# A change to a kernel

A Trainium2 kernel in Tile for eight cores. Each change is traced through the code before it is run; then its result is given, and at the end why.

## The inputs

From the reference program:

~~~python
kernel_name = 'mk_macaron_d1_jaxref_r8_19b785'
_drawn_inputs = setup_float32
def setup_float32(seed: int=0):
    np.random.seed(seed)
    _w = jnp.asarray
    def _L0_attn_setup():
        import jax, jax.numpy as jnp
        from jax import lax
        import numpy as np
        D_MODEL, D_INNER, D_STATE, D_CONV, DT_RANK = (128, 256, 16, 4, 64)
        B, L = (2, 128)
        key = jax.random.key(0)
        ks = jax.random.split(key, 10)
        s = lambda *sh: 1.0 / np.sqrt(sh[0])
        return {'x': jax.random.normal(ks[0], (B, L, D_MODEL), jnp.float32), 'W_in': jax.random.normal(ks[1], (D_MODEL, 2 * D_INNER), jnp.float32) * s(D_MODEL), 'conv_w': jax.random.normal(ks[2], (D_INNER, D_CONV), jnp.float32) * s(D_CONV), 'conv_b': jax.random.normal(ks[3], (D_INNER,), jnp.float32) * 0.1, 'W_x': jax.random.normal(ks[4], (D_INNER, DT_RANK + 2 * D_STATE), jnp.float32) * s(D_INNER), 'W_dt': jax.random.normal(ks[5], (DT_RANK, D_INNER), jnp.float32) * s(DT_RANK), 'b_dt': jax.random.uniform(ks[6], (D_INNER,), jnp.float32, -4.0, -2.0), 'A_log': jnp.log(jnp.broadcast_to(jnp.arange(1, D_STATE + 1, dtype=jnp.float32), (D_INNER, D_STATE))), 'D_param': jnp.ones((D_INNER,), jnp.float32), 'W_out': jax.random.normal(ks[7], (D_INNER, D_MODEL), jnp.float32) * s(D_INNER)}
    _L0_attn_in = _L0_attn_setup()
    def _L0_ffn_setup():
        import jax, jax.numpy as jnp
        import numpy as np
        B, S, H = (2, 128, 128)
        E, F = (8, 512)
        GATE_TEMP = 0.1
        key = jax.random.key(0)
        ks = jax.random.split(key, 6)
        s_h = 1.0 / np.sqrt(H)
        s_f = 1.0 / np.sqrt(F)
        return {'hidden_states': jax.random.normal(ks[0], (B, S, H), dtype=jnp.float32), 'w_router': jax.random.normal(ks[1], (H, E), dtype=jnp.float32) * s_h, 'w_gating': jax.random.normal(ks[2], (H, E), dtype=jnp.float32) * s_h, 'w_gate': jax.random.normal(ks[3], (E, H, F), dtype=jnp.float32) * s_h, 'w_up': jax.random.normal(ks[4], (E, H, F), dtype=jnp.float32) * s_h, 'w_down': jax.random.normal(ks[5], (E, F, H), dtype=jnp.float32) * s_f}
    _L0_ffn_in = _L0_ffn_setup()
    _d = {'L0_attn_x': _L0_attn_in['x'], 'L0_attn_W_in': _L0_attn_in['W_in'], 'L0_attn_conv_w': _L0_attn_in['conv_w'], 'L0_attn_conv_b': _L0_attn_in['conv_b'], 'L0_attn_W_x': _L0_attn_in['W_x'], 'L0_attn_W_dt': _L0_attn_in['W_dt'], 'L0_attn_b_dt': _L0_attn_in['b_dt'], 'L0_attn_A_log': _L0_attn_in['A_log'], 'L0_attn_D_param': _L0_attn_in['D_param'], 'L0_attn_W_out': _L0_attn_in['W_out'], 'L0_ffn_w_router': _L0_ffn_in['w_router'], 'L0_ffn_w_gating': _L0_ffn_in['w_gating'], 'L0_ffn_w_gate': _L0_ffn_in['w_gate'], 'L0_ffn_w_up': _L0_ffn_in['w_up'], 'L0_ffn_w_down': _L0_ffn_in['w_down']}
    _x0 = _d['L0_attn_x']
    _d['L0_attn_x'] = jax.random.normal(jax.random.fold_in(jax.random.key(0), 1), (4, 1024, 128), dtype=_x0.dtype)
    del _x0
    return _d
def setup_float32(seed=0):
    import zlib
    import numpy as np
    out = dict(_drawn_inputs(seed))
    spreads = {'L0_attn_D_param': (1.0, 0.2)}
    factors = {}
    for name, (base, spread) in spreads.items():
        noise = np.random.default_rng([zlib.crc32(name.encode()), seed]).standard_normal(out[name].shape)
        drawn = base * np.exp(spread * noise) if base else spread * noise
        out[name] = jnp.asarray(drawn.astype(out[name].dtype))
    for name, factor in factors.items():
        out[name] = (out[name] * factor).astype(out[name].dtype)
    return out
def setup_inputs():
    return {k: jnp.asarray(v).astype(jnp.bfloat16) for k, v in setup_float32(0).items()}
~~~

## The kernel

This version passes the check below.

~~~python
import functools
import math
import concourse.bass as bass
import concourse.tile as tile
from concourse import mybir
from concourse.libnrt import (
    TRN2_NUM_CORES_PER_NODE,
    PhysicalAddress,
    get_dma_mask_from_physical,
    logical_to_physical_core_id,
)
BF = mybir.dt.bfloat16
F32 = mybir.dt.float32
AF = mybir.ActivationFunctionType
OP = mybir.AluOpType
AX = mybir.AxisListType
ET = mybir.EngineType
NODE = TRN2_NUM_CORES_PER_NODE
NE, H, F, DI, NS = 8, 128, 512, 256, 16
NCH = 2
RAW = 2
TC = 512
TO = 256
BOTH = ("core_a", "core_b")
def input_shard_spec():
    return {
        "L0_attn_x": (BOTH, None, None),
        "L0_attn_W_dt": (None, "hbm"),
        "L0_attn_b_dt": ("hbm",),
        "L0_attn_A_log": ("hbm", None),
        "L0_attn_D_param": ("hbm",),
    }
@functools.cache
def _phys(base, r, node_id_4):
    return logical_to_physical_core_id(base + r, node_id_4, trn_type="TRN2")
def _route(arm, to_rank, skip=0, count=16):
    base = arm.logical - arm.logical % 8
    dst = _phys(base, to_rank, arm.node_id_4)
    full = get_dma_mask_from_physical(int(arm) % NODE, dst)
    eng = [e for e in range(16) if full >> e & 1 and not skip >> e & 1][:count]
    assert len(eng) == count, (eng, count)
    mask = sum(1 << e for e in eng)
    return PhysicalAddress.from_phys(dst), mask
def _transfer(arm, to_rank, src, dst, sem, skip=0, count=8):
    pa, mask = _route(arm, to_rank, skip, count)
    return bass.RemoteDMATransfer(
        dma_engine_mask=mask,
        srcs=[src],
        dsts=[bass.Dst(dst, rid=pa.rid, pnc=pa.pnc, write_sem=sem.sem)],
        alu_op=bass.HOSTGEN_ALU_COPY,
    ), mask
def kernel(tc: tile.TileContext, ins: dict, outs: list) -> None:
    nc = tc.nc
    out = outs[0]
    I = {k.replace("L0_attn_", "").replace("L0_ffn_", ""): v for k, v in ins.items()}
    from contextlib import ExitStack
    with ExitStack() as es:
        P1 = es.enter_context(tc.sbuf_pool(name="const", bufs=1))
        W2 = es.enter_context(tc.sbuf_pool(name="work", bufs=2))
        W3 = es.enter_context(tc.sbuf_pool(name="work3", bufs=3))
        WA = es.enter_context(tc.sbuf_pool(name="decay", bufs=6))
        W4 = es.enter_context(tc.sbuf_pool(name="work4", bufs=4))
        WD = es.enter_context(tc.sbuf_pool(name="diags", bufs=7))
        PS = es.enter_context(tc.psum_pool(name="ps", bufs=2))
        PS1 = es.enter_context(tc.psum_pool(name="ps1", bufs=1))
        XN = [P1.tile([128, 16 + TC], BF, name=f"XN{c}") for c in range(NCH)]
        Y = [P1.tile([128, 2, TO], BF, name=f"Y{c}") for c in range(NCH)]
        G = [P1.tile([128, 8, 2 * H], BF, name=f"G{c}") for c in range(NCH)]
        for c in range(NCH):
            nc.gpsimd.memset(XN[c][:, 0:16], 0.0)
            nc.vector.memset(G[c][:].rearrange("p r f -> p (r f)").bitcast(F32), 0.0)
        cc = es.enter_context(
            tc.collective(
                replica_groups=[list(range(8))],
                shared_outs=[*(t[:] for t in XN), *(t[:] for t in Y), *(t[:] for t in G)],
                sems=3 * NCH,
            )
        )
        sem_x, sem_y, sem_g = cc.sems[0:NCH], cc.sems[NCH:2 * NCH], cc.sems[2 * NCH:3 * NCH]
        es.enter_context(tc.manual_schedule(engines={ET.Activation, ET.Pool, ET.PE}))
        pid = nc.sync.partition_id()
        hb = nc.sync.snap(pid % 2)
        xin = P1.tile([128, NCH, 2 * H], BF, name="xin")
        xv = I["x"][:, :, :].rearrange("b (c h p j) d -> (b h) p c (j d)", c=NCH, h=2, p=128, j=2)
        nc.sync.dma_start(out=xin[:], in_=xv[bass.ds(hb, 1), :, :, :].rearrange("h p c f -> p (h c) f"))
        wr = P1.tile([128, 2, NE], BF, name="wr")
        nc.scalar.dma_start(out=wr[:, 0, :], in_=I["w_router"][:, :])
        nc.scalar.dma_start(out=wr[:, 1, :], in_=I["w_gating"][:, :])
        wg = P1.tile([128, NE, F], BF, name="wg")
        wu = P1.tile([128, NE, F], BF, name="wu")
        wd = P1.tile([128, NE, 4, H], BF, name="wd")
        for e0, e1 in ((0, 1), (1, 2), (2, 4), (4, 8)):
            nc.sync.dma_start(out=wg[:, e0:e1, :], in_=I["w_gate"][e0:e1, :, :].rearrange("e h f -> h e f"))
            nc.sync.dma_start(out=wu[:, e0:e1, :], in_=I["w_up"][e0:e1, :, :].rearrange("e h f -> h e f"))
            nc.scalar.dma_start(
                out=wd[:, e0:e1].rearrange("p e c h -> p e (c h)"),
                in_=I["w_down"][e0:e1, :, :].rearrange("e (p c) h -> p e (c h)", c=4),
            )
        ohb = nc.sync.snap(1 - hb)
        win = P1.tile([128, 3, 128], BF, name="win")
        wiv = I["W_in"][:, :].rearrange("h (q d) -> q h d", d=128)
        cwv = I["conv_w"][:, :].rearrange("(q d) k -> q (d k)", q=2)
        cwb = P1.tile([128, 2, 128, 4], BF, name="cwb")
        cb = P1.tile([1, 2, 128], BF, name="cb")
        cbc = P1.tile([128, 2], BF, name="cbc")
        cbv = I["conv_b"][:].rearrange("(q d) -> q d", q=2)
        wx = P1.tile([128, 2, 96], BF, name="wx")
        wxv = I["W_x"][:, :].rearrange("(q d) c -> q d c", q=2)
        for i, r in ((0, hb), (1, ohb)):
            nc.sync.dma_start(out=win[:, i, :], in_=wiv[bass.ds(r, 1), :, :].rearrange("q h d -> h (q d)"))
            nc.sync.dma_start(
                out=cwb[:, i].rearrange("p d k -> p (d k)"),
                in_=cwv[bass.ds(r, 1), :].rearrange("q f -> (q f)").partition_broadcast(128),
            )
            nc.sync.dma_start(out=cb[:, i, :], in_=cbv[bass.ds(r, 1), :])
            nc.sync.dma_start(out=cbc[:, i:i + 1], in_=cbv[bass.ds(r, 1), :].rearrange("q d -> d q"))
            nc.sync.dma_start(out=wx[:, i, :], in_=wxv[bass.ds(r, 1), :, :].rearrange("q d c -> d (q c)"))
        nc.sync.dma_start(
            out=win[:, 2, :], in_=wiv[bass.ds(nc.sync.snap(hb + 2), 1), :, :].rearrange("q h d -> h (q d)")
        )
        wdt = P1.tile([64, 128], BF, name="wdt")
        nc.sync.dma_start(out=wdt[:], in_=I["W_dt"][:, :])
        bdt = P1.tile([128, 1], BF, name="bdt")
        nc.sync.dma_start(out=bdt[:], in_=I["b_dt"][:].rearrange("(d o) -> d o", o=1))
        alog = P1.tile([128, NS], BF, name="alog")
        nc.sync.dma_start(out=alog[:], in_=I["A_log"][:, :])
        dpb = P1.tile([128, 1], BF, name="dpb")
        nc.sync.dma_start(out=dpb[:], in_=I["D_param"][:].rearrange("(d o) -> d o", o=1))
        wo = P1.tile([128, 2, H], BF, name="wo")
        nc.sync.dma_start(out=wo[:], in_=I["W_out"][:, :].rearrange("(s d) h -> d s h", s=2))
        mhalf = P1.tile([128, 4], F32, name="mhalf")
        nc.gpsimd.memset(mhalf[:], -0.5)
        ident = P1.tile([128, 128], BF, name="ident")
        nc.gpsimd.memset(ident[:], 1.0)
        nc.gpsimd.affine_select(
            out=ident[:], in_=ident[:], pattern=[[1, 128]], compare_op=OP.is_equal, fill=0.0,
            base=0, channel_multiplier=-1,
        )
        base = P1.tile([128, 2, 2, NE], F32, name="base")
        nc.gpsimd.memset(base[:, :, 0], math.e)
        nc.gpsimd.memset(base[:, :, 1], math.exp(10.0))
        ones = P1.tile([1, TC], BF, name="ones")
        nc.gpsimd.memset(ones[:], 1.0)
        def diag(out, in_, n):
            nc.gpsimd.affine_select(
                out=out, in_=in_.unsqueeze(2).to_broadcast([128, n, 128]),
                pattern=[[0, n], [1, 128]], compare_op=OP.is_equal, fill=0.0, base=0, channel_multiplier=-1,
            )
        def busy(lhs, rhs, n, cols):
            for i in range(n):
                nc.tensor.matmul(warm[:, 0:cols], lhs, rhs, start=True, stop=True)
        warm = PS1.tile([128, TC], F32, name="warm", tag="py")
        busy(ident[:], ident[:].unsqueeze(1).to_broadcast([128, 2, 128]), 22, 256)
        K = {}
        def variance(X):
            st = W2.tile([128, 2, 6], F32, name="st")
            mv = W2.tile([128, 2, 2], F32, name="mv")
            for j in range(2):
                nc.vector.bn_stats(st[:, j], X[:, j])
                nc.vector.bn_aggr(mv[:, j], st[:, j])
            ve = W2.tile([128, 2], F32, name="ve")
            nc.vector.tensor_scalar(ve[:], mv[:, :, 1], 1e-5, None, op0=OP.add)
            return mv, ve
        def normalize(X, stats):
            mv, ve = stats
            rs = W2.tile([128, 2], F32, name="rs")
            nc.gpsimd.tensor_tensor(rs[:], ve[:], mhalf[:, 0:2], op=OP.pow)
            xn = W3.tile([128, 2, H], BF, name="xn")
            for j in range(2):
                nc.vector.tensor_scalar(
                    xn[:, j], X[:, j], mv[:, j, 0:1], rs[:, j:j + 1], op0=OP.subtract, op1=OP.mult
                )
            return xn
        def chain(shape, dt, name):
            if K.get("free"):
                return PS1.tile(shape, dt, name=name, tag="py")
            return PS.tile(shape, dt, name=name, tag="m")
        def transposed(xn):
            pt = chain([128, 2, 128], BF, "pt")
            for j in range(2):
                nc.tensor.transpose(pt[:, j], xn[:, j], ident[:])
            return pt
        def flip(P):
            pt = transposed(P["xn"])
            P["xT"] = W2.tile([128, 2, 128], BF, name="xT")
            nc.vector.tensor_copy(P["xT"][:], pt[:])
        def logits(P):
            xT = P["xT"]
            pl = chain([128, 2, 2, NE], F32, "pl")
            for j in range(2):
                nc.tensor.matmul(pl[:, j], xT[:, j], wr[:], start=True, stop=True)
            mx = W2.tile([128, 2, 2], F32, name="mx")
            nc.vector.tensor_reduce(mx[:], pl[:], axis=AX.X, op=OP.max)
            lg = W2.tile([128, 2, 2, NE], F32, name="lg")
            nc.vector.tensor_tensor(
                lg[:], pl[:], mx[:].unsqueeze(3).to_broadcast([128, 2, 2, NE]), op=OP.subtract
            )
            P["lg"] = lg
        def weigh(P, on_pool=False):
            lg = P["lg"]
            ex = W2.tile([128, 2, 2, NE], F32, name="ex")
            if on_pool:
                nc.gpsimd.tensor_tensor(ex[:], base[:], lg[:], op=OP.pow)
            else:
                nc.scalar.activation(ex[:, :, 0], lg[:, :, 0], AF.Exp)
                nc.scalar.activation(ex[:, :, 1], lg[:, :, 1], AF.Exp, scale=10.0)
            sm = W2.tile([128, 2, 2], F32, name="sm")
            nc.vector.tensor_reduce(sm[:], ex[:], axis=AX.X, op=OP.add)
            pp = W2.tile([128, 2, NE], F32, name="pp")
            nc.vector.tensor_tensor(pp[:], ex[:, :, 0], ex[:, :, 1], op=OP.mult)
            sp = W2.tile([128, 2], F32, name="sp")
            nc.vector.tensor_reduce(sp[:], pp[:], axis=AX.X, op=OP.add)
            ss = W2.tile([128, 2], F32, name="ss")
            nc.vector.tensor_tensor(ss[:], sm[:, :, 0], sm[:, :, 1], op=OP.mult)
            nc.vector.scalar_tensor_tensor(ss[:], ss[:], 1e-9, sp[:], op0=OP.mult, op1=OP.add)
            rc = W2.tile([128, 2], F32, name="rc")
            nc.vector.reciprocal(rc[:], ss[:])
            cw = W2.tile([128, NE, 2], F32, name="cw")
            nc.vector.scalar_tensor_tensor(
                cw[:].rearrange("p e j -> p j e"), pp[:], 0.5, rc[:].unsqueeze(2).to_broadcast([128, 2, NE]),
                op0=OP.mult, op1=OP.mult,
            )
            dc = W2.tile([128, NE - RAW, 2, 128], BF, name="dc")
            for ep in range(RAW // 2, NE // 2):
                diag(
                    dc[:, 2 * ep - RAW:2 * ep + 2 - RAW].rearrange("p e j t -> p (e j) t"),
                    cw[:, 2 * ep:2 * ep + 2].rearrange("p e j -> p (e j)"), 4,
                )
            P["xe"] = W2.tile([128, NE - RAW, TO], BF, name="xe")
            P.update(dc=dc, cw=cw)
        def scale(P, ep):
            pb = PS.tile([128, 2, 2, 128], F32, name="pb", tag="m")
            for k in range(2):
                for j in range(2):
                    nc.tensor.matmul(pb[:, k, j], P["xn"][:, j], P["dc"][:, 2 * ep + k - RAW, j], start=True, stop=True)
            P["pb", ep] = pb
        def scaled(P, ep):
            nc.scalar.copy(
                P["xe"][:, 2 * ep - RAW:2 * ep + 2 - RAW, :], P["pb", ep][:].rearrange("p k j t -> p k (j t)")
            )
        def ffn(P, X, hooks):
            xf = P["xT"][:].rearrange("p j t -> p (j t)")
            P["X"] = X
            hidden = {}
            def down(i):
                e, cp = divmod(i, 2)
                if i == 0:
                    P["both"] = PS1.tile([128, 2, 2, H], F32, name="acc")
                    P["acc"] = P["both"][:, 0]
                    P["raw", 0] = P["both"][:, 1]
                if e == 1 and cp == 0:
                    P["raw", 1] = PS.tile([128, 2, H], F32, name="raw", tag="m")[:]
                to, first, last = (P["raw", e], e, e) if e < RAW else (P["acc"], RAW, NE - 1)
                for k in range(2):
                    c = 2 * cp + k
                    for j in range(2):
                        nc.tensor.matmul(
                            to[:, j], hidden[i][:, k, j * 128:(j + 1) * 128], wd[:, e, c, :],
                            start=(e == first and c == 0 and j == 0), stop=(e == last and c == 3 and j == 1),
                        )
            for i in range(2 * NE):
                e, cp = divmod(i, 2)
                for f in hooks.get(i, ()):
                    f()
                g = PS.tile([128, 2, TO], F32, name="g")
                u = PS.tile([128, 2, TO], F32, name="u")
                for k in range(2):
                    wsl = slice(2 * cp + k, F, 4)
                    nc.tensor.matmul(g[:, k], wg[:, e, wsl], xf, start=True, stop=True)
                for k in range(2):
                    wsl = slice(2 * cp + k, F, 4)
                    nc.tensor.matmul(
                        u[:, k], wu[:, e, wsl], xf if e < RAW else P["xe"][:, e - RAW, :], start=True, stop=True
                    )
                sg = W4.tile([128, 2, TO], BF, name="sg")
                nc.scalar.activation(sg[:], g[:], AF.Silu)
                hh = W4.tile([128, 2, TO], BF, name="hh")
                nc.vector.tensor_tensor(hh[:], u[:], sg[:], op=OP.mult)
                hidden[i] = hh
                if i >= 2:
                    down(i - 2)
                yield
            for i in (2 * NE - 2, 2 * NE - 1):
                down(i)
                yield
        def fold(P, e):
            R = W2.tile([128, 2, H], F32, name="XR")
            for j in range(2):
                nc.vector.scalar_tensor_tensor(
                    R[:, j], P["raw", e][:, j], P["cw"][:, e, j:j + 1], P["X"][:, j], op0=OP.mult, op1=OP.add
                )
            P["X"] = R[:]
        def back(P, R):
            nc.vector.tensor_tensor(R[:], P["acc"], P["X"], op=OP.add)
        def send_x(c, xn2):
            pt = transposed(xn2)
            xs = W2.tile([128, TO], BF, name="xs")
            nc.vector.tensor_copy(xs[:].rearrange("h (p j) -> h j p", j=2), pt[:])
            for arm in tc.SwitchCoreId([ET.Pool]):
                r = arm.logical % 8
                at = 16 + (r % 2) * TO
                t1, m1 = _transfer(arm, r, xs[:], XN[c][:, at:at + TO], sem_x[c])
                t2, m2 = _transfer(arm, r ^ 1, xs[:], XN[c][:, at:at + TO], sem_x[c], skip=m1)
                cc.remote_dma_fused([t1, t2])
        def mamba_setup():
            Aneg = P1.tile([128, NS], F32, name="Aneg")
            af = P1.tile([128, NS], F32, name="af")
            nc.gpsimd.tensor_copy(af[:], alog[:])
            nc.gpsimd.tensor_tensor(Aneg[:], base[:, 0, 0, 0:1].to_broadcast([128, NS]), af[:], op=OP.pow)
            nc.gpsimd.tensor_scalar(Aneg[:], Aneg[:], -1.0, None, op0=OP.mult)
            cbf = P1.tile([128, 2], F32, name="cbf")
            nc.gpsimd.tensor_copy(cbf[:], cbc[:])
            bdtf = P1.tile([128, 1], F32, name="bdtf")
            nc.gpsimd.tensor_copy(bdtf[:], bdt[:])
            diagD = P1.tile([128, 128], BF, name="diagD")
            nc.gpsimd.tensor_tensor(diagD[:], ident[:], dpb[:, 0:1].to_broadcast([128, 128]), op=OP.mult)
            wh = P1.tile([128, 3, 128], BF, name="wh")
            nc.gpsimd.tensor_scalar(wh[:], win[:], 0.5, None, op0=OP.mult)
            cbh = P1.tile([1, 2, 128], BF, name="cbh")
            nc.gpsimd.tensor_scalar(cbh[:], cb[:], 0.5, None, op0=OP.mult)
            wk = P1.tile([128, 2, 4, 128], BF, name="wk")
            for i in range(2):
                for k in range(4):
                    nc.gpsimd.tensor_tensor(wk[:, i, k, :], wh[:, i, :], cwb[:, i, :, k], op=OP.mult)
            K.update(Aneg=Aneg, bdtf=bdtf, diagD=diagD, wh=wh, cbh=cbh, cbf=cbf, wk=wk)
        def dt_weights():
            pw = PS.tile([64, 2, 128], BF, name="pw", tag="m")
            for i in range(2):
                nc.tensor.transpose(pw[:, i], wx[:, i, 0:64], ident[:])
            wxT = P1.tile([64, 2, 128], BF, name="wxT")
            nc.vector.tensor_copy(wxT[:], pw[:])
            pv = PS.tile([128, 2, 128], F32, name="pv", tag="m")
            for i in range(2):
                nc.tensor.matmul(pv[:, i], wxT[:, i], wdt[:], start=True, stop=True)
            wc = P1.tile([128, 2, 128], BF, name="wc")
            nc.vector.tensor_copy(wc[:], pv[:])
            K.update(wc=wc)
        def silu2(out, p, by_tanh, bias=0.0):
            if by_tanh:
                th = W2.tile([128, TC], BF, name="th")
                nc.scalar.activation(th[:], p[:], AF.Tanh)
                nc.vector.scalar_tensor_tensor(out, th[:], 1.0, p[:], op0=OP.add, op1=OP.mult)
            else:
                nc.scalar.activation(out, p[:], AF.Silu, scale=2.0, bias=bias)
        def prefix(c, S):
            xc = P1.tile([128, 2, TC], BF, name=f"xc{c}")
            sz = P1.tile([128, TC], BF, name=f"sz{c}")
            bc = P1.tile([128, 32, 4], BF, name=f"bc{c}")
            S.update(xc=xc, sz=sz, bc=bc, dg={})
            T = {}
            def arrive():
                cc.wait_inc(sem_x[c], 16, acquire=[XN[c][:, 16:16 + TC]])
                if c + 1 < NCH:
                    nc.gpsimd.tensor_copy(XN[c + 1][:, 13:16], XN[c][:, 16 + TC - 3:16 + TC])
            def conv(i, k0, k1):
                if k0 == 0:
                    T[i] = PS.tile([128, TC], F32, name="pc", tag="m")
                    if c:
                        nc.tensor.matmul(T[i][:], K["cbh"][:, i], ones[:], start=True, stop=False)
                for k in range(k0, k1):
                    nc.tensor.matmul(
                        T[i][:], K["wk"][:, i, k, :], XN[c][:, 13 + k:13 + k + TC],
                        start=(c == 0 and k == 0), stop=(k == 3),
                    )
            def act(i):
                silu2(xc[:, i], T[i], c > 0, 0.0 if c else K["cbf"][:, i:i + 1])
            def z():
                T[2] = PS.tile([128, TC], F32, name="pz", tag="m")
                nc.tensor.matmul(T[2][:], K["wh"][:, 2], XN[c][:, 16:16 + TC], start=True, stop=True)
            def actz():
                silu2(sz[:], T[2], c > 0)
            def project_bc():
                pbc = PS.tile([128, 4, 32], F32, name="pbc", tag="m")
                for j in range(4):
                    for i in range(2):
                        nc.tensor.matmul(
                            pbc[:, j], xc[:, i, j * 128:(j + 1) * 128], wx[:, i, 64:96], start=(i == 0), stop=(i == 1)
                        )
                nc.vector.tensor_copy(bc[:].rearrange("p n j -> p j n"), pbc[:])
            def project_dt():
                S["pdt"] = PS.tile([128, TC], F32, name="pdt", tag="m")
                for i in range(2):
                    nc.tensor.matmul(S["pdt"][:], K["wc"][:, i], xc[:, i], start=(i == 0), stop=(i == 1))
            return {
                "arrive": arrive, "a": lambda: conv(0, 0, 2), "b": lambda: conv(0, 2, 4), "z": z, "actz": actz,
                "c": lambda: conv(1, 0, 2), "d": lambda: conv(1, 2, 4), "act0": lambda: act(0), "act1": lambda: act(1),
                "bc": project_bc, "dt": project_dt,
            }
        def bcdiag(S, k):
            dg = WD.tile([128, 2, 2, 4, 128], BF, name="dg")
            for w in range(2):
                diag(
                    dg[:, w].rearrange("p n j t -> p (n j) t"),
                    S["bc"][:, 16 * w + 2 * k:16 * w + 2 * k + 2, :].rearrange("p n j -> p (n j)"), 8,
                )
            S["dg"][k] = dg
        def steps(c, S):
            dt = P1.tile([128, TC], F32, name=f"dt{c}")
            nc.scalar.activation(dt[:], S["pdt"][:], AF.Softplus, bias=K["bdtf"][:, 0:1])
            dtx = W2.tile([128, TC], BF, name="dtx")
            nc.vector.tensor_tensor(dtx[:], dt[:], S["xc"][:, 0], op=OP.mult)
            S.update(dt=dt, dtx=dtx, dA={})
        def flip_dtx(c, S):
            ptx = PS.tile([128, 4, 128], BF, name="ptx", tag="m")
            for j in range(4):
                nc.tensor.transpose(ptx[:, j], S["dtx"][:, j * 128:(j + 1) * 128], ident[:])
            dtxT = P1.tile([128, 4, 128], BF, name=f"dtxT{c}")
            nc.vector.tensor_copy(dtxT[:], ptx[:])
            S["dtxT"] = dtxT
        def decay(S, n):
            dA = WA.tile([128, TC], F32, name="dA")
            nc.scalar.activation(dA[:], S["dt"][:], AF.Exp, scale=K["Aneg"][:, n:n + 1])
            S["dA"][n] = dA
        LEAD = 4
        def inputs(S, n):
            pb = PS.tile([128, 4, 128], F32, name="pB", tag="g")
            for j in range(4):
                nc.tensor.matmul(pb[:, j], S["dtxT"][:, j], S["dg"][n // 2][:, 0, n % 2, j], start=True, stop=True)
            S["pB", n] = pb
        def outputs(S, n):
            for j in range(4):
                nc.tensor.matmul(
                    S["py"][:, j * 128:(j + 1) * 128], S["hT", n][:, j], S["dg"][n // 2][:, 1, n % 2, j], start=False,
                    stop=(n == NS - 1 and j == 3),
                )
        def skip(S):
            S["py"] = PS1.tile([128, TC], F32, name="py")
            nc.tensor.matmul(S["py"][:], K["diagD"][:], S["xc"][:, 0], start=True, stop=False)
        def scans(c, S, prev, hooks):
            S["h"] = {}
            inputs(S, 0)
            if c == 0:
                skip(S)
            for n in range(NS):
                if n + 1 < NS:
                    inputs(S, n + 1)
                for f in hooks.get(n, ()):
                    f()
                if c + 1 < NCH:
                    hc = P1.tile([128, TC], BF, name=f"h{c}_{n}")
                else:
                    hc = W3.tile([128, TC], BF, name="hc")
                S["h"][n] = hc
                nc.vector.tensor_tensor_scan(
                    out=hc[:], data0=S["dA"].pop(n)[:], data1=S.pop(("pB", n))[:].rearrange("p j t -> p (j t)"),
                    initial=0.0 if prev is None else prev["h"][n][:, TC - 1:TC], op0=OP.mult, op1=OP.add,
                )
                ph = PS.tile([128, 4, 128], BF, name="ph", tag="u")
                for j in range(4):
                    nc.tensor.transpose(ph[:, j], hc[:, j * 128:(j + 1) * 128], ident[:])
                if n + LEAD < NS:
                    decay(S, n + LEAD)
                hT = W4.tile([128, 4, 128], BF, name="hT")
                nc.scalar.copy(hT[:], ph[:])
                S["hT", n] = hT
                if n == 1 and prev is not None:
                    skip(S)
                    outputs(S, 0)
                elif n > 1 or (n == 1 and prev is None):
                    outputs(S, n - 1)
        def send_y(c, S):
            yg = W2.tile([128, TC], BF, name="yg")
            nc.vector.tensor_tensor(yg[:], S["py"][:], S["sz"][:], op=OP.mult)
            for arm in tc.SwitchCoreId([ET.Pool]):
                r = arm.logical % 8
                hbs = r % 2
                t1, m1 = _transfer(arm, r, yg[:, hbs * TO:(hbs + 1) * TO], Y[c][:, hbs], sem_y[c])
                t2, m2 = _transfer(arm, r ^ 1, yg[:, (1 - hbs) * TO:(2 - hbs) * TO], Y[c][:, hbs], sem_y[c], skip=m1)
                cc.remote_dma_fused([t1, t2])
        X2 = [P1.tile([128, 2, H], F32, name=f"X2_{c}") for c in range(NCH)]
        def project(c, X1):
            cc.wait_inc(sem_y[c], 16, acquire=[Y[c][:]])
            po = chain([128, 2, H], F32, "po")
            for j in range(2):
                for s in range(2):
                    nc.tensor.matmul(po[:, j], Y[c][:, s, j:TO:2], wo[:, s], start=(s == 0), stop=(s == 1))
            nc.vector.tensor_tensor(X2[c][:], po[:], X1[:], op=OP.add)
        ov = out[:, :, :].rearrange("b (c h p j) d -> c h p b (j d)", c=NCH, h=2, p=128, j=2)
        def send_out(c, P):
            X3 = P1.tile([128, 2, H], BF, name=f"X3_{c}")
            back(P, X3)
            for arm in tc.SwitchCoreId([ET.Pool]):
                r = arm.logical % 8
                t1, _ = _transfer(arm, 0, X3[:].rearrange("p j d -> p (j d)"), G[c][:, r], sem_g[c], count=8)
                cc.remote_dma_fused([t1])
        def store(c):
            for arm in tc.SwitchCoreId([ET.Pool]):
                if arm.logical % 8 == 0:
                    cc.wait_inc(sem_g[c], 8 * 8, acquire=[G[c][:]])
            gv = G[c][:].rearrange("p (b h) f -> h p b f", h=2)
            nc.sync.dma_start(out=ov[c, 0], in_=gv[0])
            (nc.scalar if c == NCH - 1 else nc.sync).dma_start(out=ov[c, 1], in_=gv[1])
        xin4 = xin[:].rearrange("p c (j d) -> p c j d", j=2)
        X1 = [P1.tile([128, 2, H], F32, name=f"X1_{c}") for c in range(NCH)]
        S = [{}, {}]
        def at(f, *args):
            return functools.partial(f, *args)
        def run(gen, n=18):
            for _ in range(n):
                next(gen, None)
        def silu_table(i):
            nc.scalar.activation(dummy[:, i:i + 1], mhalf[:, 0:1], AF.Silu)
        dummy = P1.tile([128, 2], F32, name="dummy")
        P = [{}, {}, {}, {}]
        V = [variance(xin4[:, c]) for c in range(NCH)]
        for c in range(NCH):
            P[c]["xn"] = normalize(xin4[:, c], V[c])
        for c in range(NCH):
            flip(P[c])
            logits(P[c])
        weigh(P[0])
        weigh(P[1])
        silu_table(0)
        f1a = ffn(P[0], xin4[:, 0], {
            2: [at(scale, P[0], 1)], 3: [at(scaled, P[0], 1)], 4: [at(scale, P[0], 2), at(fold, P[0], 0)],
            5: [at(scaled, P[0], 2)], 6: [at(scale, P[0], 3), at(fold, P[0], 1)], 7: [at(scaled, P[0], 3), mamba_setup],
            9: [at(scale, P[1], 1)], 10: [at(scaled, P[1], 1), dt_weights], 11: [at(scale, P[1], 2)],
            12: [at(scaled, P[1], 2)], 13: [at(scale, P[1], 3)], 14: [at(scaled, P[1], 3)],
        })
        run(f1a, 2)
        busy(ident[:], P[0]["xT"][:].rearrange("p j t -> p (j t)"), 12, 256)
        run(f1a, 14)
        pre = prefix(0, S[0])
        N = {}
        def residual(c):
            back(P[c], X1[c])
            N["v", c] = variance(X1[c])
        def norm2(c):
            N[c] = normalize(X1[c], N["v", c])
        f1b = ffn(P[1], xin4[:, 1], {
            2: [at(residual, 0)], 3: [at(norm2, 0)], 4: [at(fold, P[1], 0)],
            5: [lambda: send_x(0, N[0])], 6: [at(fold, P[1], 1)],
            8: [pre["arrive"], pre["a"]], 9: [pre["b"], pre["c"]], 10: [pre["d"], pre["act0"]], 11: [pre["act1"], pre["z"]],
            12: [pre["actz"], pre["bc"]], 13: [at(bcdiag, S[0], 0)], 14: [at(bcdiag, S[0], 1), pre["dt"]],
            15: [at(bcdiag, S[0], 2)],
        })
        run(f1b, 1)
        run(f1a, 1)
        run(f1b, 1)
        run(f1a, 1)
        run(f1b, 14)
        steps(0, S[0])
        run(f1b, 2)
        flip_dtx(0, S[0])
        residual(1)
        bcdiag(S[0], 3)
        for n in range(LEAD):
            decay(S[0], n)
        norm2(1)
        bcdiag(S[0], 4)
        pre = prefix(1, S[1])
        scans(0, S[0], None, {
            3: [lambda: send_x(1, N[1]), at(bcdiag, S[0], 5)], 4: [at(bcdiag, S[0], 6)],
            5: [at(bcdiag, S[0], 7), pre["arrive"]], 6: [pre["a"]], 7: [pre["b"]], 8: [pre["act0"], pre["c"]],
            9: [pre["d"]], 10: [pre["act1"], pre["z"]], 11: [pre["actz"], pre["bc"]],
            12: [pre["dt"], at(bcdiag, S[1], 0)], 13: [at(steps, 1, S[1]), at(bcdiag, S[1], 1)],
            14: [at(decay, S[1], 0), at(bcdiag, S[1], 2)], 15: [at(decay, S[1], 1), at(flip_dtx, 1, S[1])],
        })
        decay(S[1], 2)
        decay(S[1], 3)
        def f2_residual(c):
            project(c, X1[c])
            N["f", c] = variance(X2[c])
        def f2_norm(c):
            P[2 + c]["xn"] = normalize(X2[c][:], N["f", c])
        scans(1, S[1], S[0], {
            0: [at(bcdiag, S[1], 3)], 1: [at(outputs, S[0], NS - 1), at(send_y, 0, S[0]), at(bcdiag, S[1], 4)],
            4: [at(bcdiag, S[1], 5), at(f2_residual, 0)], 5: [at(f2_norm, 0)], 6: [at(bcdiag, S[1], 6)],
            8: [at(flip, P[2]), at(bcdiag, S[1], 7)], 10: [at(logits, P[2])],
            13: [at(weigh, P[2]), at(silu_table, 1)],
        })
        K["free"] = True
        f2a = ffn(P[2], X2[0][:], {
            1: [at(outputs, S[1], NS - 1), at(send_y, 1, S[1])],
            3: [at(scale, P[2], 1)], 4: [at(scaled, P[2], 1), at(scale, P[2], 2), at(fold, P[2], 0)],
            5: [at(scaled, P[2], 2), at(f2_residual, 1)], 6: [at(scale, P[2], 3), at(fold, P[2], 1)],
            7: [at(scaled, P[2], 3), at(f2_norm, 1)], 10: [at(flip, P[3])], 12: [at(logits, P[3])], 14: [at(weigh, P[3])],
        })
        run(f2a, 16)
        def early(c):
            send_out(c, P[2 + c])
        f2b = ffn(P[3], X2[1][:], {
            2: [at(early, 0)], 3: [at(scale, P[3], 1)],
            4: [at(scaled, P[3], 1), at(scale, P[3], 2), at(fold, P[3], 0)],
            5: [at(scaled, P[3], 2)], 6: [at(scale, P[3], 3), at(fold, P[3], 1)], 7: [at(scaled, P[3], 3)],
            9: [at(store, 0)],
        })
        run(f2b, 1)
        run(f2a, 1)
        run(f2b, 1)
        run(f2a, 1)
        run(f2b)
        send_out(1, P[3])
        store(1)
~~~

## The check

Each version is built for the chip and then run in the instruction-level simulator with its race detector on. The run must end, and the outputs must be finite and agree with the reference within bounds. A version can fail by a data race, a semaphore race, a deadlock, NaN or inf, wrong values, a read of memory that it has not written, or a refusal by the build. The simulator fills memory that was never written with NaN and refuses most reads of bytes that still belong to an earlier tile. Tile gives a tile its slot at its first write; tiles of one tag take their slots in the order in which the code first writes them, while other ready work may be reordered; a deadlock over slots is found when the kernel is built.

## Change 1, to the kernel above

~~~diff
--- before.py
+++ after.py
@@ -161,10 +161,12 @@
             ve = W2.tile([128, 2], F32, name="ve")
             nc.vector.tensor_scalar(ve[:], mv[:, :, 1], 1e-5, None, op0=OP.add)
             return mv, ve
-        def normalize(X, stats):
-            mv, ve = stats
+        def rstd(V):
             rs = W2.tile([128, 2], F32, name="rs")
-            nc.gpsimd.tensor_tensor(rs[:], ve[:], mhalf[:, 0:2], op=OP.pow)
+            nc.gpsimd.tensor_tensor(rs[:], V[1][:], mhalf[:, 0:2], op=OP.pow)
+            return V[0], rs
+        def normalize(X, V):
+            mv, rs = V
             xn = W3.tile([128, 2, H], BF, name="xn")
             for j in range(2):
                 nc.vector.tensor_scalar(
@@ -181,14 +183,18 @@
                 nc.tensor.transpose(pt[:, j], xn[:, j], ident[:])
             return pt
         def flip(P):
-            pt = transposed(P["xn"])
+            P["pt"] = transposed(P["xn"])
+        def flipped(P):
             P["xT"] = W2.tile([128, 2, 128], BF, name="xT")
-            nc.vector.tensor_copy(P["xT"][:], pt[:])
+            nc.vector.tensor_copy(P["xT"][:], P["pt"][:])
         def logits(P):
             xT = P["xT"]
             pl = chain([128, 2, 2, NE], F32, "pl")
             for j in range(2):
                 nc.tensor.matmul(pl[:, j], xT[:, j], wr[:], start=True, stop=True)
+            P["pl"] = pl
+        def exponents(P):
+            pl = P["pl"]
             mx = W2.tile([128, 2, 2], F32, name="mx")
             nc.vector.tensor_reduce(mx[:], pl[:], axis=AX.X, op=OP.max)
             lg = W2.tile([128, 2, 2, NE], F32, name="lg")
@@ -196,14 +202,16 @@
                 lg[:], pl[:], mx[:].unsqueeze(3).to_broadcast([128, 2, 2, NE]), op=OP.subtract
             )
             P["lg"] = lg
-        def weigh(P, on_pool=False):
+        def exps(P, on_pool=False):
             lg = P["lg"]
-            ex = W2.tile([128, 2, 2, NE], F32, name="ex")
+            P["ex"] = ex = W2.tile([128, 2, 2, NE], F32, name="ex")
             if on_pool:
                 nc.gpsimd.tensor_tensor(ex[:], base[:], lg[:], op=OP.pow)
             else:
                 nc.scalar.activation(ex[:, :, 0], lg[:, :, 0], AF.Exp)
                 nc.scalar.activation(ex[:, :, 1], lg[:, :, 1], AF.Exp, scale=10.0)
+        def weigh(P):
+            ex = P["ex"]
             sm = W2.tile([128, 2, 2], F32, name="sm")
             nc.vector.tensor_reduce(sm[:], ex[:], axis=AX.X, op=OP.add)
             pp = W2.tile([128, 2, NE], F32, name="pp")
@@ -327,8 +335,10 @@
             pw = PS.tile([64, 2, 128], BF, name="pw", tag="m")
             for i in range(2):
                 nc.tensor.transpose(pw[:, i], wx[:, i, 0:64], ident[:])
-            wxT = P1.tile([64, 2, 128], BF, name="wxT")
-            nc.vector.tensor_copy(wxT[:], pw[:])
+            K["wxT"] = P1.tile([64, 2, 128], BF, name="wxT")
+            nc.vector.tensor_copy(K["wxT"][:], pw[:])
+        def dt_weights2():
+            wxT = K["wxT"]
             pv = PS.tile([128, 2, 128], F32, name="pv", tag="m")
             for i in range(2):
                 nc.tensor.matmul(pv[:, i], wxT[:, i], wdt[:], start=True, stop=True)
@@ -423,44 +433,45 @@
                     S["py"][:, j * 128:(j + 1) * 128], S["hT", n][:, j], S["dg"][n // 2][:, 1, n % 2, j], start=False,
                     stop=(n == NS - 1 and j == 3),
                 )
-        def skip(S):
-            S["py"] = PS1.tile([128, TC], F32, name="py")
+        def skip(c, S):
+            S["py"] = PS1.tile([128, TC], F32, name="py", tag="py" if c else "acc")
             nc.tensor.matmul(S["py"][:], K["diagD"][:], S["xc"][:, 0], start=True, stop=False)
-        def scans(c, S, prev, hooks):
-            S["h"] = {}
-            inputs(S, 0)
-            if c == 0:
-                skip(S)
-            for n in range(NS):
-                if n + 1 < NS:
-                    inputs(S, n + 1)
-                for f in hooks.get(n, ()):
+        def scans(hooks):
+            inputs(S[0], 0)
+            skip(0, S[0])
+            for m in range(NCH * NS):
+                c, n = divmod(m, NS)
+                if n == 0:
+                    S[c]["h"] = {}
+                for f in hooks.get(m, ()):
                     f()
+                if m + 1 < NCH * NS:
+                    inputs(S[(m + 1) // NS], (m + 1) % NS)
                 if c + 1 < NCH:
                     hc = P1.tile([128, TC], BF, name=f"h{c}_{n}")
                 else:
                     hc = W3.tile([128, TC], BF, name="hc")
-                S["h"][n] = hc
+                S[c]["h"][n] = hc
                 nc.vector.tensor_tensor_scan(
-                    out=hc[:], data0=S["dA"].pop(n)[:], data1=S.pop(("pB", n))[:].rearrange("p j t -> p (j t)"),
-                    initial=0.0 if prev is None else prev["h"][n][:, TC - 1:TC], op0=OP.mult, op1=OP.add,
+                    out=hc[:], data0=S[c]["dA"].pop(n)[:],
+                    data1=S[c].pop(("pB", n))[:].rearrange("p j t -> p (j t)"),
+                    initial=S[c - 1]["h"][n][:, TC - 1:TC] if c else 0.0, op0=OP.mult, op1=OP.add,
                 )
                 ph = PS.tile([128, 4, 128], BF, name="ph", tag="u")
                 for j in range(4):
                     nc.tensor.transpose(ph[:, j], hc[:, j * 128:(j + 1) * 128], ident[:])
                 if n + LEAD < NS:
-                    decay(S, n + LEAD)
+                    decay(S[c], n + LEAD)
                 hT = W4.tile([128, 4, 128], BF, name="hT")
                 nc.scalar.copy(hT[:], ph[:])
-                S["hT", n] = hT
-                if n == 1 and prev is not None:
-                    skip(S)
-                    outputs(S, 0)
-                elif n > 1 or (n == 1 and prev is None):
-                    outputs(S, n - 1)
+                S[c]["hT", n] = hT
+                if m >= 2:
+                    outputs(S[(m - 2) // NS], (m - 2) % NS)
+        def gate_y(S):
+            S["yg"] = W2.tile([128, TC], BF, name="yg")
+            nc.vector.tensor_tensor(S["yg"][:], S["py"][:], S["sz"][:], op=OP.mult)
         def send_y(c, S):
-            yg = W2.tile([128, TC], BF, name="yg")
-            nc.vector.tensor_tensor(yg[:], S["py"][:], S["sz"][:], op=OP.mult)
+            yg = S["yg"]
             for arm in tc.SwitchCoreId([ET.Pool]):
                 r = arm.logical % 8
                 hbs = r % 2
@@ -503,19 +514,23 @@
         dummy = P1.tile([128, 2], F32, name="dummy")
         P = [{}, {}, {}, {}]
         V = [variance(xin4[:, c]) for c in range(NCH)]
+        V = [rstd(v) for v in V]
         for c in range(NCH):
             P[c]["xn"] = normalize(xin4[:, c], V[c])
         for c in range(NCH):
             flip(P[c])
+            flipped(P[c])
             logits(P[c])
-        weigh(P[0])
-        weigh(P[1])
+            exponents(P[c])
+        for c in range(NCH):
+            exps(P[c])
+            weigh(P[c])
         silu_table(0)
         f1a = ffn(P[0], xin4[:, 0], {
             2: [at(scale, P[0], 1)], 3: [at(scaled, P[0], 1)], 4: [at(scale, P[0], 2), at(fold, P[0], 0)],
             5: [at(scaled, P[0], 2)], 6: [at(scale, P[0], 3), at(fold, P[0], 1)], 7: [at(scaled, P[0], 3), mamba_setup],
             9: [at(scale, P[1], 1)], 10: [at(scaled, P[1], 1), dt_weights], 11: [at(scale, P[1], 2)],
-            12: [at(scaled, P[1], 2)], 13: [at(scale, P[1], 3)], 14: [at(scaled, P[1], 3)],
+            12: [at(scaled, P[1], 2), dt_weights2], 13: [at(scale, P[1], 3)], 14: [at(scaled, P[1], 3)],
         })
         run(f1a, 2)
         busy(ident[:], P[0]["xT"][:].rearrange("p j t -> p (j t)"), 12, 256)
@@ -526,7 +541,7 @@
             back(P[c], X1[c])
             N["v", c] = variance(X1[c])
         def norm2(c):
-            N[c] = normalize(X1[c], N["v", c])
+            N[c] = normalize(X1[c], rstd(N["v", c]))
         f1b = ffn(P[1], xin4[:, 1], {
             2: [at(residual, 0)], 3: [at(norm2, 0)], 4: [at(fold, P[1], 0)],
             5: [lambda: send_x(0, N[0])], 6: [at(fold, P[1], 1)],
@@ -549,40 +564,41 @@
         norm2(1)
         bcdiag(S[0], 4)
         pre = prefix(1, S[1])
-        scans(0, S[0], None, {
-            3: [lambda: send_x(1, N[1]), at(bcdiag, S[0], 5)], 4: [at(bcdiag, S[0], 6)],
-            5: [at(bcdiag, S[0], 7), pre["arrive"]], 6: [pre["a"]], 7: [pre["b"]], 8: [pre["act0"], pre["c"]],
-            9: [pre["d"]], 10: [pre["act1"], pre["z"]], 11: [pre["actz"], pre["bc"]],
-            12: [pre["dt"], at(bcdiag, S[1], 0)], 13: [at(steps, 1, S[1]), at(bcdiag, S[1], 1)],
-            14: [at(decay, S[1], 0), at(bcdiag, S[1], 2)], 15: [at(decay, S[1], 1), at(flip_dtx, 1, S[1])],
-        })
-        decay(S[1], 2)
-        decay(S[1], 3)
         def f2_residual(c):
             project(c, X1[c])
             N["f", c] = variance(X2[c])
+        def f2_rstd(c):
+            N["f", c] = rstd(N["f", c])
         def f2_norm(c):
             P[2 + c]["xn"] = normalize(X2[c][:], N["f", c])
-        scans(1, S[1], S[0], {
-            0: [at(bcdiag, S[1], 3)], 1: [at(outputs, S[0], NS - 1), at(send_y, 0, S[0]), at(bcdiag, S[1], 4)],
-            4: [at(bcdiag, S[1], 5), at(f2_residual, 0)], 5: [at(f2_norm, 0)], 6: [at(bcdiag, S[1], 6)],
-            8: [at(flip, P[2]), at(bcdiag, S[1], 7)], 10: [at(logits, P[2])],
-            13: [at(weigh, P[2]), at(silu_table, 1)],
+        scans({
+            3: [lambda: send_x(1, N[1]), at(bcdiag, S[0], 5)], 4: [at(bcdiag, S[0], 6)],
+            5: [at(bcdiag, S[0], 7), pre["arrive"], pre["a"]], 6: [pre["b"]], 7: [pre["act0"], pre["c"]],
+            8: [pre["d"]], 9: [pre["act1"], pre["z"]], 10: [pre["actz"]], 11: [pre["bc"], at(bcdiag, S[1], 0)],
+            12: [pre["dt"], at(steps, 1, S[1]), at(bcdiag, S[1], 1)],
+            13: [at(decay, S[1], 0)], 14: [at(decay, S[1], 1), at(bcdiag, S[1], 2)],
+            15: [at(flip_dtx, 1, S[1]), at(decay, S[1], 2), at(decay, S[1], 3)],
+            16: [at(skip, 1, S[1]), at(bcdiag, S[1], 3)], 18: [at(gate_y, S[0]), at(send_y, 0, S[0]), at(bcdiag, S[1], 4)],
+            20: [at(bcdiag, S[1], 5)], 21: [at(f2_residual, 0)], 22: [at(f2_rstd, 0), at(f2_norm, 0), at(bcdiag, S[1], 6)],
+            24: [at(flip, P[2]), at(flipped, P[2]), at(bcdiag, S[1], 7)], 25: [at(logits, P[2]), at(exponents, P[2])],
+            28: [at(exps, P[2]), at(weigh, P[2]), at(silu_table, 1)],
         })
         K["free"] = True
+        es.enter_context(tc.manual_schedule(engines={ET.DVE}))
+        def early(c):
+            send_out(c, P[2 + c])
         f2a = ffn(P[2], X2[0][:], {
-            1: [at(outputs, S[1], NS - 1), at(send_y, 1, S[1])],
+            1: [at(outputs, S[1], NS - 2)], 2: [at(outputs, S[1], NS - 1), at(gate_y, S[1]), at(send_y, 1, S[1])],
             3: [at(scale, P[2], 1)], 4: [at(scaled, P[2], 1), at(scale, P[2], 2), at(fold, P[2], 0)],
-            5: [at(scaled, P[2], 2), at(f2_residual, 1)], 6: [at(scale, P[2], 3), at(fold, P[2], 1)],
-            7: [at(scaled, P[2], 3), at(f2_norm, 1)], 10: [at(flip, P[3])], 12: [at(logits, P[3])], 14: [at(weigh, P[3])],
+            5: [at(scaled, P[2], 2), at(f2_residual, 1)], 6: [at(scale, P[2], 3), at(fold, P[2], 1), at(f2_rstd, 1)],
+            7: [at(scaled, P[2], 3), at(f2_norm, 1)], 8: [at(flip, P[3])], 9: [at(flipped, P[3])],
+            10: [at(logits, P[3])], 11: [at(exponents, P[3]), at(exps, P[3], True)],
         })
         run(f2a, 16)
-        def early(c):
-            send_out(c, P[2 + c])
         f2b = ffn(P[3], X2[1][:], {
-            2: [at(early, 0)], 3: [at(scale, P[3], 1)],
-            4: [at(scaled, P[3], 1), at(scale, P[3], 2), at(fold, P[3], 0)],
-            5: [at(scaled, P[3], 2)], 6: [at(scale, P[3], 3), at(fold, P[3], 1)], 7: [at(scaled, P[3], 3)],
+            2: [at(early, 0)], 3: [at(weigh, P[3])],
+            4: [at(scale, P[3], 1), at(fold, P[3], 0)], 5: [at(scaled, P[3], 1), at(scale, P[3], 2)],
+            6: [at(scaled, P[3], 2), at(scale, P[3], 3), at(fold, P[3], 1)], 7: [at(scaled, P[3], 3)],
             9: [at(store, 0)],
         })
         run(f2b, 1)
~~~

### Trace

1. Hunks in order.
   - `normalize` splits into `rstd` (Pool pow, `rs` in W2) and `normalize`.
   - `flip` splits into `flip`/`flipped`, `logits` into `logits`/`exponents`, and `weigh` into `exps`/`weigh`. PSUM tiles `pt` and `pl` now live across calls.
   - `dt_weights` splits, and `dt_weights2` allocates `pv` (tag "m").
   - `skip` takes `c`. `py` of chunk 0 moves to tag "acc", and chunk 1 keeps tag "py".
   - `scans` becomes one loop of 32 trips. Hooks run before `inputs`, and `outputs` lags by two.
   - `send_y` loses its multiply to `gate_y`.
   - The opening sequence is rewritten, and `dt_weights2` is hooked at 12 of `f1a`.
   - The scan hooks are merged and renumbered. DVE is added to the manual schedule after the scans.
   - The hooks of `f2a` and `f2b` move. `weigh(P[3])` goes to hook 3 of `f2b`, `scale(P[3],1)` to 4 and `scaled(P[3],1)` to 5.

2. Names of the split functions. `rstd` returns `V[0], rs`, and `normalize` unpacks `mv, rs`. The first use is `V = [rstd(v) for v in V]`. `norm2` wraps `rstd`, and `f2_rstd` runs before `f2_norm` in both places (trip 22; `f2a` 6 then 7). `P["pt"]`, `P["pl"]`, `P["lg"]` and `P["ex"]` are each set before use: `P[2]` at 24, 24, 25, 25, 28, 28; `P[3]` at 8, 9, 10, 11, 11 and then `f2b` 3. The names close.

3. Does the Pool form of `exps` hold? `nc.gpsimd.tensor_tensor(ex[:], base[:], lg[:], op=OP.pow)` has three SBUF operands of [128,2,2,8]. `base` holds e and e^10, written at the start by memset. The result is exp(lg) and exp(10 lg), and no PSUM operand appears. Legal.

4. Is the "acc" bank free for `py` of chunk 0? Its earlier owner is `P[1]["both"]`, last read by `residual(1)`, which is written before `scans`. The next owner is `P[2]["both"]`, first written by `down(0)` at i=2 of `f2a`. `gate_y(S[0])` at trip 18 reads `py` before that. For tag "py", `warm` ends with the second `busy`; chunk 1 takes the bank at trip 16 and is read by `gate_y(S[1])` at hook 2 of `f2a`; then `po` comes at hook 5, `pt` at 8 and `pl` at 10, each evacuated before the next. No overlap.

5. Run the scan loop.
   - Trip 0: `inputs(S[0],1)`, scan 0, no outputs.
   - Trip 2: `outputs(S[0],0)`, with `skip(0)` already issued with `start=True`.
   - Trip 15: hooks run `flip_dtx(1)` first, and then `inputs(S[1],0)` finds `dtxT`.
   - Trip 16: `skip(1)`, then scan of chunk 1 with `initial` from `S[0]["h"][0]`, then `outputs(S[0],14)`.
   - Trip 17: `outputs(S[0],15)`, which has `stop`. Hook 18 then gates `py`.
   - Trip 31: `outputs(S[1],13)`. `f2a` hooks 1 and 2 add 14 and 15 before the gate. `hT` has four buffers against three live.

6. `dg` has seven slots. Index 8 (`S[1]`, 0) at trip 11 needs index 1, whose last reader is `outputs(S[0],3)` at trip 5. Index 14 (`S[1]`, 6) at 22 needs index 7, last read at trip 17. Index 15 at 24 needs index 8, last read by `outputs(S[1],1)` at 19. On the reading side, `inputs(S[1],14)` at trip 29 wants dg 7, made at 24, and `inputs(S[1],4)` at 19 wants dg 2, made at 14. No cycle.

7. `dA` has six slots. `decay(S[1],0)` at hook 13 is the 17th tile and needs that of scan 10. `decay(S[1],3)` at hook 15 is the 20th and needs scan 13. Both scans precede. `steps(1)` at 12 resets `dA` before any of them.

8. Tag "m" during the scans: T[0] at 5, T[1] at 7, T[2] at 9 (T[0] read at 7), `pbc` at 11 (T[1] read at 9), `pdt` at 12 (T[2] read at 10), `ptx` at 15, `po` at 21, `pt` at 24, `pl` at 25. Each reader comes before the next taker.

9. Now the scaled inputs of each `ffn`. The consumer is `xf if e < RAW else P["xe"][:, e - RAW, :]`, with `e, cp = divmod(i, 2)` and RAW = 2. At i=4, e=2, so PE reads `xe[:, 0]`. Hooks of index i run before these matmuls in the same trip. Which hook has written `xe[:, 0:2]` by i=4?
   - `f1a`: `scaled(P[0],1)` at 3.
   - `f1b`: `scaled(P[1],1)` at hook 10 of `f1a`.
   - `f2a`: `scaled(P[2],1)` at 4, just ahead of the matmul.
   - `f2b`: hook 4 is `[at(scale, P[3], 1), at(fold, P[3], 0)]`. `scale` only writes `pb` in PSUM. `scaled(P[3], 1)` sits in hook 5.

10. Follow `f2b` by hand. Hook 3: `weigh(P[3])` creates `P["xe"] = W2.tile(...)` without writing it. Trip 4: `scale` fills `pb`; `g` uses `xT`; the two `u` matmuls read `P[3]["xe"][:, 0, :]`. Trip 5: `scaled` writes `xe[:, 0:2]` for the first time. The other pairs are on time: e=4 at i=8 has `scaled(2)` at 6, and e=6 at i=12 has `scaled(3)` at 7. Only trip 4 is early.

11. Could scheduling move the write ahead? Dependencies come from written order, so the later copy becomes a write after that read. PE and Activation are also under `manual_schedule`. `run(f2b, 1)` twice and then `run(f2b)` keep the trip numbers. So the read precedes the tile's first write on every core. So the tile has no slot of its own yet, and as it is the fourth `xe` of two buffers, what lies in its bytes belongs to an earlier `xe`.

12. Remaining place: tag "m" in `f2b`. `pb1` at 4, `raw` by `down(2)` at 4, `pb2` after `scaled(1)` at 5, `pb3` at 6. Should `pb3` wait for `raw`, that wait is on `fold(P[3],1)` on DVE, which needs only PE work of trips 4 and 5. No cycle. `dc` and `cw` exist from hook 3.

13. Weighing: slots, banks and the scan order hold. The read of `xe[:, 0]` in trip 4 of `f2b`, one trip before its first write, happens on every schedule. The forecast is a read of memory not written under that tile. Wrong values, or a deadlock over the slot that the tile lacks, are less likely forms of the same fault.

Verdict before the run: it reads memory that it has not written, or goes out of bounds (chance of passing: 3 in 100).

### Result

The version read memory that it had not written, or went out of bounds.

~~~text
concourse.bass_interp.WorkerFailure: Worker process crashed during simulation: 1 (exit code 1), 2 (exit code 1), 5 (exit code 1), 6 (exit code 1)
Worker 1 raised RuntimeError: Attempt to read data for sbuf tensor xe_4646 (id: 363) accessed memory that's potentially conflicting with
- xe_310 (line 237, id: 69)
(The other workers' errors are in this exception's `raised`, and on stderr.)
~~~

## Why change 1 failed

Another version passed the same check. Against the failing version:

~~~diff
--- before.py
+++ after.py
@@ -596,9 +596,9 @@
         })
         run(f2a, 16)
         f2b = ffn(P[3], X2[1][:], {
-            2: [at(early, 0)], 3: [at(weigh, P[3])],
-            4: [at(scale, P[3], 1), at(fold, P[3], 0)], 5: [at(scaled, P[3], 1), at(scale, P[3], 2)],
-            6: [at(scaled, P[3], 2), at(scale, P[3], 3), at(fold, P[3], 1)], 7: [at(scaled, P[3], 3)],
+            2: [at(early, 0), at(weigh, P[3])], 3: [at(scale, P[3], 1)],
+            4: [at(scaled, P[3], 1), at(fold, P[3], 0)], 5: [at(scale, P[3], 2)],
+            6: [at(scaled, P[3], 2), at(fold, P[3], 1)], 7: [at(scale, P[3], 3)], 8: [at(scaled, P[3], 3)],
             9: [at(store, 0)],
         })
         run(f2b, 1)
~~~

The message refuses a read of `xe_4646`, whose bytes still belong to `xe_310`, an `xe` made earlier in `weigh`. It does not name the reading instruction, but only the `u` matmuls of `ffn` read an `xe`, and the only ones written ahead of their tile's first write are those of trip 4 in `f2b`.

At i=4, e=2 and cp=0, so `xf if e < RAW else P["xe"][:, e - RAW, :]` selects `xe[:, 0, :]`. The hooks of a trip run first, but hook 4 is `[at(scale, P[3], 1), at(fold, P[3], 0)]`, and `scale` fills only the PSUM tile `pb`. The copy into `xe[:, 0:2]` is `at(scaled, P[3], 1)` in hook 5, one trip late. `weigh` at hook 3 merely creates the tile. The deciding rule is stated with the check: the simulator refuses most reads of bytes that still belong to an earlier tile. The read meets bytes an earlier `xe` holds.

The repair puts `weigh` in hook 2, `scale` in 3 and `at(scaled, P[3], 1)` in 4, ahead of the matmul: a cure. The original kernel was protected in the same way, with `scaled` in hook 4.

A chip, not run, would be harmed by the code's own order: both trip-4 `u` matmuls would use operands not yet computed for `P[3]`.

The trace in hindsight. Steps 9 to 11 decided it: hook 4 of `f2b` lacks `scaled`, and the bytes belong to an earlier `xe`, as the message confirms.

Step 12 has a false reason: fold "needs only PE work of trips 4 and 5". `fold` also reads `P["cw"]` from `weigh` and `P["X"]`, the result of `fold(P[3],0)`; neither adds a cycle. Its slot worry, `pb3` taking the slot of `raw` while `fold(P[3],1)` is written after it, did not stop the build, since simulation began. The rest of that run is not shown; the passing version puts `fold` at 6 and `scale` at 7. The recounted slots of steps 6 to 8 hold, though the list of step 8 leaves out one tile of tag "m": the `pt` that `send_x(1, N[1])` takes through `chain` at trip 3. It is copied to `xs` in the same hook, before T[1] takes its slot at 7, so the conclusion stands.

To carry over. When hooks of a software-pipelined loop are moved later, check for each tile that the hook doing its first write, here `scaled` rather than `scale` or the `tile()` call, still runs no later than the trip whose matmul reads it.
